# A change to a kernel

A Trainium2 kernel in Tile for eight cores. Each change is traced through the code before it is run; then its result is given, and at the end why.

## The inputs

From the reference program:

~~~python
kernel_name = 'mk_conv_attn_hybrid_d2_conv_nhwc256_r2_672dbb'
~~~

The reference program's inputs, by name, type and shape, before any split over the cores:

~~~text
x: bfloat16 [4, 32, 32, 128]
L0_conv_v_w: bfloat16 [128, 256]
L0_conv_v_b: bfloat16 [256]
L0_conv_qd_w: bfloat16 [128, 144]
L0_conv_qd_b: bfloat16 [144]
L0_conv_qs_w: bfloat16 [128, 72]
L0_conv_qw_w: bfloat16 [128, 72]
L0_conv_qw_b: bfloat16 [72]
L0_conv_out_w: bfloat16 [256, 128]
L0_conv_out_b: bfloat16 [128]
L0_conv_prior: bfloat16 [1, 1, 1, 1, 9, 2]
L0_conv_dscale: bfloat16 [1, 1, 1, 8, 1, 1]
L1_attn_W_x: bfloat16 [256, 128]
L1_attn_b_x: bfloat16 [256]
L1_attn_W_slice: bfloat16 [32, 32]
L1_attn_b_slice: bfloat16 [32]
L1_attn_W_temp: bfloat16 [1, 32]
L1_attn_b_temp: bfloat16 [1]
L1_attn_W_out: bfloat16 [128, 256]
L1_attn_b_out: bfloat16 [128]
L1_ffn_Wr: bfloat16 [128, 8]
L1_ffn_br: bfloat16 [8]
L1_ffn_ln_g: bfloat16 [8, 128]
L1_ffn_ln_b: bfloat16 [8, 128]
L1_ffn_W1: bfloat16 [8, 128, 512]
L1_ffn_b1: bfloat16 [8, 512]
L1_ffn_W2: bfloat16 [8, 512, 128]
L1_ffn_b2: bfloat16 [8, 128]
~~~

## The kernel

This version passes the check below.

~~~python
import numpy as np
import ml_dtypes
import concourse.bass as bass
from concourse import mybir
F32 = mybir.dt.float32
BF = mybir.dt.bfloat16
F16 = mybir.dt.float16
U16 = mybir.dt.uint16
U32 = mybir.dt.uint32
A = mybir.AluOpType
AF = mybir.ActivationFunctionType
AX = mybir.AxisListType
TBL = 1 + 34 * 17
FRONT = 640
MAGIC = 12582912.0
LNL = float(np.log(-np.log(np.float32(1e-6))))
def input_shard_spec():
    return {"x": (("core_a", "core_b"), None, None, None)}
def _consts():
    ident = np.eye(128, dtype=np.float32)
    block = np.kron(np.eye(4), np.ones((32, 32))).astype(np.float32)
    gm = np.kron(np.eye(32), np.full((4, 4), 0.25)).astype(np.float32)
    n = np.arange(512)
    tok = 4 * (n % 128) + n // 128
    selk = np.kron(np.ones((1, 8)), np.eye(9)).astype(np.float32)
    selg = np.kron(np.eye(8), np.ones((1, 9))).astype(np.float32)
    sel = np.zeros((128, 144), np.float32)
    sel[0:9, 0:72] = selk
    sel[0:8, 72:144] = selg
    drop = np.eye(128, dtype=np.float32)
    drop[127] = -1.0
    drop[:, 127] = 0.0
    hot = np.zeros((128, 128), np.float32)
    hot[0, 127] = 1.0
    spr = np.zeros((128, 9, 128), np.float32)
    for cx in range(2):
        for g in range(2):
            for k in range(9):
                spr[cx * 18 + g * 9 + k, k, g * 64 + cx * 32 : g * 64 + cx * 32 + 32] = 1.0
    tbl = np.zeros((2, 2, 512), np.float32)
    for half in range(2):
        tbl[half, 0] = (tok % 32) * 0.5 + 1.0
        tbl[half, 1] = half * 16 + tok // 32 + 1.0
    return (
        np.concatenate([ident, block, sel], 1).astype(ml_dtypes.bfloat16),
        np.concatenate([drop, hot], 1).astype(ml_dtypes.bfloat16),
        spr.astype(ml_dtypes.bfloat16),
        np.eye(72, dtype=np.float16),
        np.concatenate([ident, gm], 1),
        tbl,
    )
class _Ordered:
    on = False
    def __init__(self, tc, eng):
        self._tc, self._eng, self._own = tc, eng, False
    def __getattr__(self, name):
        f = getattr(self._eng, name)
        if not (_Ordered.on or self._own) or name in ("partition_id", "snap"):
            return f
        def call(*a, **k):
            return self._tc.keep_in_program_order(f(*a, **k))
        return call
def kernel(tc, ins, outs):
    nc = tc.nc
    _Ordered.on = False
    V, S, T, Q = (_Ordered(tc, e) for e in (nc.vector, nc.scalar, nc.tensor, nc.sync))
    P = nc.gpsimd
    cbn, dhn, sprn, c16n, c32n, tbln = _consts()
    spr_d = nc.inline_tensor(sprn, name="cst_spr")
    dh_d = nc.inline_tensor(dhn, name="cst_dh")
    cb_d = nc.inline_tensor(cbn, name="cst_bf")
    c16_d = nc.inline_tensor(c16n, name="cst_h")
    c32_d = nc.inline_tensor(c32n, name="cst_f")
    tbl_d = nc.inline_tensor(tbln, name="cst_t")
    groups = [list(range(8))]
    with (
        tc.sbuf_pool(name="sb", bufs=1) as sb,
        tc.sbuf_pool(name="p2", bufs=1) as p2,
        tc.sbuf_pool(name="rot", bufs=2) as rot,
        tc.tile_pool(name="dr", bufs=1, space=bass.MemoryType.DRAM) as dr,
    ):
        p1_open = tc.sbuf_pool(name="p1", bufs=1)
        p1 = p1_open.__enter__()
        ps_open = tc.psum_pool(name="ps", bufs=6)
        psp = ps_open.__enter__()
        cnt = [0]
        K = tc.keep_in_program_order
        def bank(shape, dtype=F32):
            cnt[0] += 1
            return psp.tile(shape, dtype, name=f"pb{cnt[0]}", tag="pb")
        pid_s = nc.sync.partition_id()
        half = nc.sync.snap(pid_s % 2)
        S.preload_act_table_set("sigmoid_and_others")
        pid_v = V.partition_id()
        oth = V.snap((pid_v // 2) * 2 + (1 - pid_v % 2))
        ids = p2.tile([128, 8], BF, name="ids")
        V.memset(ids[:], 0.0)
        scr = p2.tile([128, 8], BF, name="scr")
        V.tensor_copy(out=scr[:, 0:1], in_=ids[:, bass.ds(oth, 1)])
        xs = ins["x"].rearrange("b h w c -> (b h w) c")
        xf = p1.tile([128, 8, 128], BF, name="xf")
        xo = sb.tile([128, 4, 128], BF, name="xo")
        cb = sb.tile([128, 400], BF, name="cb")
        c32 = sb.tile([128, 256], F32, name="c32")
        c16 = sb.tile([72, 72], F16, name="c16")
        tbl = p1.tile([72, 2, 512], F32, name="tbl")
        qdw = p1.tile([128, 144], BF, name="qdw")
        qsw = p1.tile([128, 72], BF, name="qsw")
        qww = p1.tile([128, 72], BF, name="qww")
        vw = p1.tile([128, 256], BF, name="vw")
        prs = p1.tile([9, 2], BF, name="prs")
        dsc = p1.tile([8, 1], BF, name="dsc")
        qb = p1.tile([72, 3], BF, name="qb")
        ows = sb.tile([128, 4, 128], BF, name="ows")
        vbr = p1.tile([8, 32], BF, name="vbr")
        w1 = p2.tile([128, 8, 512], BF, name="w1")
        w2 = sb.tile([128, 8, 4, 128], BF, name="w2")
        nc.sync.dma_start(out=xf[:], in_=xs.rearrange("(p t) c -> p t c", t=8))
        nc.scalar.dma_start(out=cb[:], in_=cb_d[:, :])
        nc.sync.dma_start(
            out=xo[:], in_=xs[bass.ds(half * 512, 512), :].rearrange("(p t) c -> p t c", t=4)
        )
        nc.scalar.dma_start(out=c32[:], in_=c32_d[:, :])
        nc.sync.dma_start(out=qsw[:], in_=ins["L0_conv_qs_w"][:, :])
        nc.sync.dma_start(out=qdw[:], in_=ins["L0_conv_qd_w"][:, :])
        P.dma_start(out=prs[:], in_=ins["L0_conv_prior"].rearrange("a b c d k t -> (a b c d k) t"))
        P.dma_start(out=dsc[:], in_=ins["L0_conv_dscale"].rearrange("a b c g d e -> (a b c g) (d e)"))
        P.dma_start(out=qb[:, 0:2], in_=ins["L0_conv_qd_b"].rearrange("(a b) -> a b", b=2))
        P.dma_start(out=qb[:, 2:3], in_=ins["L0_conv_qw_b"].rearrange("(a b) -> a b", b=1))
        nc.sync.dma_start(out=tbl[:], in_=tbl_d[bass.ds(half, 1), :, :].to_broadcast([72, 2, 512]))
        nc.sync.dma_start(out=qww[:], in_=ins["L0_conv_qw_w"][:, :])
        nc.sync.dma_start(out=c16[:], in_=c16_d[:, :])
        nc.sync.dma_start(out=vw[:], in_=ins["L0_conv_v_w"][:, :])
        P.dma_start(out=vbr[:], in_=ins["L0_conv_v_b"].rearrange("(g c) -> g c", c=32))
        spr = p2.tile([128, 9, 128], BF, name="spr")
        nc.sync.dma_start(out=spr[:], in_=spr_d[:, :, :])
        owd = ins["L0_conv_out_w"].rearrange("(s g c) d -> g c s d", c=32, g=2)
        for q in range(4):
            nc.sync.dma_start(out=ows[q * 32 : q * 32 + 32], in_=owd[q // 2])
        wxn = p2.tile([128, 2, 128], BF, name="wxn")
        nc.sync.dma_start(out=wxn[:], in_=ins["L1_attn_W_x"].rearrange("(a p) c -> p a c", p=128))
        won = p2.tile([128, 256], BF, name="won")
        nc.sync.dma_start(out=won[:], in_=ins["L1_attn_W_out"][:, :])
        wsn = p2.tile([32, 4, 32], BF, name="wsn")
        nc.sync.dma_start(
            out=wsn[:], in_=ins["L1_attn_W_slice"][:, :].unsqueeze(1).to_broadcast([32, 4, 32])
        )
        bvr = p2.tile([4, 128], BF, name="bvr")
        nc.sync.dma_start(out=bvr[0:2], in_=ins["L1_attn_b_x"].rearrange("(a b) -> a b", b=128))
        rep4 = lambda ap: ap.unsqueeze(1).to_broadcast([1, 4, 32])
        nc.sync.dma_start(
            out=bvr[2:3].rearrange("o (r g) -> o r g", g=32),
            in_=rep4(ins["L1_attn_b_slice"].rearrange("(a b) -> a b", a=1)),
        )
        nc.sync.dma_start(
            out=bvr[3:4].rearrange("o (r g) -> o r g", g=32), in_=rep4(ins["L1_attn_W_temp"][:, :])
        )
        btB = p2.tile([128, 1], BF, name="btB")
        nc.sync.dma_start(out=btB[:], in_=ins["L1_attn_b_temp"][:].partition_broadcast(128))
        obr = sb.tile([1, 2, 128], BF, name="obr")
        nc.sync.dma_start(out=obr[:, 0], in_=ins["L0_conv_out_b"].rearrange("(o c) -> o c", o=1))
        nc.sync.dma_start(out=obr[:, 1], in_=ins["L1_attn_b_out"].rearrange("(o c) -> o c", o=1))
        bxB = p2.tile([128, 256], BF, name="bxB")
        nc.sync.dma_start(out=bxB[:], in_=ins["L1_attn_b_x"][:].partition_broadcast(128))
        wr = p2.tile([128, 8], BF, name="wr")
        nc.sync.dma_start(out=wr[:], in_=ins["L1_ffn_Wr"][:, :])
        brB = sb.tile([128, 8], BF, name="brB")
        nc.sync.dma_start(out=brB[:], in_=ins["L1_ffn_br"][:].partition_broadcast(128))
        fv = p2.tile([8, 2, 128], BF, name="fv")
        nc.sync.dma_start(out=fv[:, 0], in_=ins["L1_ffn_ln_g"][:, :])
        nc.sync.dma_start(out=fv[:, 1], in_=ins["L1_ffn_ln_b"][:, :])
        b1r = p2.tile([1, 8, 512], BF, name="b1r")
        nc.sync.dma_start(out=b1r[:], in_=ins["L1_ffn_b1"][:, :].unsqueeze(0))
        dh = p2.tile([128, 256], BF, name="dh")
        nc.sync.dma_start(out=dh[:], in_=dh_d[:, :])
        b2n = sb.tile([8, 128], BF, name="b2n")
        nc.sync.dma_start(out=b2n[:], in_=ins["L1_ffn_b2"][:, :])
        bxr = sb.tile([1, 256], BF, name="bxr")
        nc.sync.dma_start(out=bxr[:], in_=ins["L1_attn_b_x"].rearrange("(o c) -> o c", o=1))
        one = sb.tile([1, 128], BF, name="one")
        P.memset(one[:], 1.0)
        xeb = p2.tile([128, 4, 128], BF, name="xeb")
        P.memset(xeb[:, :, 127:128], 1.0)
        nc.sync.dma_start(out=w1[:], in_=ins["L1_ffn_W1"].rearrange("e c h -> c e h"))
        idb = cb[:, 0:128]
        bm = cb[:, 128:256]
        idf = c32[:, 0:128]
        gm = c32[:, 128:256]
        cen = p2.tile([128, 128], BF, name="cen")
        mh = sb.tile([128, 4], F32, name="mh")
        P.memset(mh[:], -0.5)
        def rsqrt(out, var, eps):
            n = out.shape[-1]
            V.tensor_scalar(out=out, in0=var, scalar1=eps, scalar2=None, op0=A.add)
            P.tensor_tensor(out=out, in0=out, in1=mh[:, 0:n], op=A.pow)
        xT = bank([128, 1024], BF)
        for t in range(8):
            T.transpose(xT[:, t * 128 : t * 128 + 128], xf[:, t], idb)
        xoT = bank([128, 512], BF)
        for t in range(4):
            T.transpose(xoT[:, t * 128 : t * 128 + 128], xo[:, t], idb)
        st = sb.tile([128, 2, 6], F32, name="st")
        for i in range(2):
            V.bn_stats(out=st[:, i], in_=xT[:, i * 512 : i * 512 + 512])
        mv = sb.tile([128, 2], F32, name="mv")
        V.bn_aggr(out=mv[:], in_=st[:])
        m2 = sb.tile([128, 2], F32, name="m2")
        V.tensor_copy(out=m2[:, 0:1], in_=mv[:, 0:1])
        V.scalar_tensor_tensor(
            out=m2[:, 1:2], in0=mv[:, 0:1], scalar=mv[:, 0:1], in1=mv[:, 1:2], op0=A.mult, op1=A.add
        )
        gp = bank([128, 2])
        T.matmul(gp[:], lhsT=gm, rhs=m2[:], start=True, stop=True)
        gs = sb.tile([128, 4], F32, name="gs")
        V.tensor_copy(out=gs[:, 0:2], in_=gp[:])
        V.scalar_tensor_tensor(
            out=gs[:, 2:3], in0=gs[:, 0:1], scalar=gs[:, 0:1], in1=gs[:, 1:2], op0=A.mult, op1=A.subtract
        )
        V.tensor_scalar(out=gs[:, 3:4], in0=gs[:, 2:3], scalar1=-1.0, scalar2=0.0, op0=A.mult, op1=A.max)
        rstd = sb.tile([128, 1], F32, name="rstd")
        rsqrt(rstd[:], gs[:, 3:4], 1e-5)
        nmr = sb.tile([128, 1], F32, name="nmr")
        V.scalar_tensor_tensor(
            out=nmr[:], in0=gs[:, 0:1], scalar=-1.0, in1=rstd[:], op0=A.mult, op1=A.mult
        )
        xno = p1.tile([128, 512], BF, name="xno")
        V.tensor_scalar(out=xno[:], in0=xoT[:], scalar1=rstd[:], scalar2=nmr[:], op0=A.mult, op1=A.add)
        xn = p1.tile([128, 1024], BF, name="xn")
        S.activation(out=xn[:], in_=xT[:], func=AF.Identity, scale=rstd[:], bias=nmr[:])
        selk, selg = cb[0:9, 256:328], cb[0:8, 328:400]
        pvp = bank([72, 4])
        T.matmul(pvp[:, 0:2], lhsT=selk, rhs=prs[:], start=True, stop=True)
        T.matmul(pvp[:, 2:3], lhsT=selg, rhs=dsc[:], start=True, stop=True)
        pvf = sb.tile([72, 4], F32, name="pvf")
        V.tensor_tensor(out=pvf[:, 0:2], in0=pvp[:, 0:2], in1=qb[:, 0:2], op=A.add)
        V.tensor_copy(out=pvf[:, 2:3], in_=pvp[:, 2:3])
        V.tensor_copy(out=pvf[:, 3:4], in_=qb[:, 2:3])
        qdv = qdw[:].rearrange("p (a b) -> p a b", b=2)
        pp = []
        for w_ in (qsw[:], qdv[:, :, 1], qdv[:, :, 0], qww[:]):
            b_ = bank([72, 512])
            T.matmul(b_[:], lhsT=w_, rhs=xno[:], start=True, stop=True)
            pp.append(b_)
        p_s, p_y, p_x, p_w = pp
        ft = lambda nm, dt=F32: p1.tile([72, 2, 256], dt, name=nm)
        sig, wgt = ft("sig"), ft("wgt", BF)
        for th in range(2):
            S.activation(
                out=sig[:, th], in_=p_s[:, th * 256 : th * 256 + 256], func=AF.Sigmoid, bias=pvf[:, 2:3]
            )
        for th in range(2):
            S.activation(
                out=wgt[:, th], in_=p_w[:, th * 256 : th * 256 + 256], func=AF.Identity, bias=pvf[:, 3:4]
            )
        vbp = bank([128, 8])
        for q in range(4):
            T.matmul(
                vbp[q * 32 : q * 32 + 32], lhsT=vbr[:], rhs=idb[0:8, 0:8], start=True, stop=True,
                tile_position=(0, q * 32),
            )
        vb = sb.tile([128, 4], F32, name="vb")
        for gs in range(2):
            V.tensor_copy(
                out=vb[gs * 64 : gs * 64 + 64],
                in_=vbp[gs * 64 : gs * 64 + 64].rearrange("p (s g) -> p s g", g=2)[:, :, gs],
            )
        vt = sb.tile([128, FRONT + 4 * TBL, 2], BF, name="vt")
        P.memset(vt[:].rearrange("p a b -> p (a b)").bitcast(F32), 0.0)
        xn5 = xn[:].rearrange("p (u v y q) -> p v y q u", u=4, v=2, q=4)
        for s_ in range(4):
            vp = bank([128, 32, 16])
            for q in range(4):
                g = 2 * s_ + q // 2
                for r in range(2):
                    T.matmul(
                        vp[q * 32 : q * 32 + 32, r * 16 : r * 16 + 16],
                        lhsT=vw[:, g * 32 : g * 32 + 32],
                        rhs=xn5[:, q % 2, r * 16 : r * 16 + 16],
                        start=True, stop=True, tile_position=(0, q * 32), skip_group_check=True,
                    )
            base = FRONT + s_ * TBL + 1
            row = lambda r: vt[:, base + r * 17 : base + (r + 32) * 17, :].rearrange(
                "p (y x) j -> p y x j", x=17
            )
            S.activation(out=row(1)[:, :, 0:16, 0], in_=vp[:], func=AF.Identity, bias=vb[:, s_ : s_ + 1])
            P.tensor_copy(out=row(0)[:, :, 0:16, 1], in_=row(1)[:, :, 0:16, 0])
        uy, ux, fl, dx = ft("uy"), ft("ux"), ft("fl"), ft("dx")
        ey, ty, ty1, ex, ox = (ft(nm, F16) for nm in ("ey", "ty", "ty1", "ex", "ox"))
        fy, ax, wj0, wj1 = (ft(nm, BF) for nm in ("fy", "ax", "wj0", "wj1"))
        idt = p1.tile([72, 2, 16, 4, 16], F16, name="idt")
        wc = p1.tile([72, 2, 2, 256, 2], BF, name="wc")
        wdr = dr.tile([2, 8, 2, 9, 512], BF, name="wdr")
        w36 = p2.tile([128, 2, 512], BF, name="w36")
        P.memset(w36[:].rearrange("p a b -> p (a b)").bitcast(F32), 0.0)
        idx = sb.tile([128, 2, 4, 9, 16], U16, name="idx")
        w16 = lambda ap: ap.rearrange("p (h l) -> p h l", l=16)
        def prepare_a(th):
            h = lambda t_: t_[:, th]
            for pq, i, u, m in ((p_y, 1, uy, 6.0), (p_x, 0, ux, 3.0)):
                c = slice(th * 256, th * 256 + 256)
                V.scalar_tensor_tensor(
                    out=h(u), in0=pq[:, c], scalar=pvf[:, i : i + 1], in1=h(sig), op0=A.add, op1=A.mult
                )
                V.scalar_tensor_tensor(out=h(u), in0=h(u), scalar=m, in1=tbl[:, i, c], op0=A.mult, op1=A.add)
            V.tensor_scalar(out=h(uy), in0=h(uy), scalar1=0.0, scalar2=33.0, op0=A.max, op1=A.min)
            V.tensor_scalar(out=h(ux), in0=h(ux), scalar1=0.5, scalar2=17.0, op0=A.max, op1=A.min)
            V.tensor_scalar(out=h(fl), in0=h(uy), scalar1=-0.5, scalar2=MAGIC, op0=A.add, op1=A.add)
            V.tensor_scalar(out=h(ex), in0=h(ux), scalar1=MAGIC, scalar2=-MAGIC, op0=A.add, op1=A.add)
            V.tensor_scalar(out=h(ey), in0=h(fl), scalar1=-MAGIC, scalar2=0.0, op0=A.add, op1=A.max)
            V.tensor_tensor(out=h(dx), in0=h(ux), in1=h(ex), op=A.subtract)
            S.activation(out=h(ax), in_=h(dx), func=AF.Abs, scale=2.0)
        def send_weights(th):
            for cx in range(2):
                Q.dma_start(
                    out=w36[cx * 18 : cx * 18 + 18, th],
                    in_=wc[th * 54 : th * 54 + 18, th, cx].rearrange("p a b -> p (a b)"),
                )
            for cx in range(2):
                Q.dma_start(
                    out=wdr[th, :, cx].rearrange("g k n -> g k n"),
                    in_=wc[:, th, cx].rearrange("p a b -> p (a b)"),
                )
        def prepare_b(th):
            h = lambda t_: t_[:, th]
            def weights():
                V.tensor_tensor(out=h(fy), in0=h(uy), in1=h(ey), op=A.subtract)
                V.tensor_tensor(out=h(wj1), in0=h(fy), in1=h(wgt), op=A.mult)
                V.tensor_tensor(out=h(wj0), in0=h(wgt), in1=h(wj1), op=A.subtract)
                wjs = (wj0, wj1)
                for jj in (1, 0):
                    V.tensor_tensor(out=wc[:, th, 1, :, jj], in0=h(ax), in1=h(wjs[jj]), op=A.mult)
                for jj in (1, 0):
                    V.tensor_tensor(out=wc[:, th, 0, :, jj], in0=h(wjs[jj]), in1=wc[:, th, 1, :, jj], op=A.subtract)
            if th == 1:
                weights()
                yield
            V.tensor_scalar(out=h(ty), in0=h(ey), scalar1=17.0, scalar2=None, op0=A.mult)
            V.tensor_scalar(out=h(ty1), in0=h(ey), scalar1=17.0, scalar2=-1.0, op0=A.mult, op1=A.add)
            V.tensor_tensor(out=idt[:, th, :, 0], in0=w16(h(ex)), in1=w16(h(ty)), op=A.add)
            V.scalar_tensor_tensor(out=h(ox), in0=h(dx), scalar=0.0, in1=h(ex), op0=A.is_gt, op1=A.add)
            S.copy(out=idt[:, th, :, 1], in_=idt[:, th, :, 0])
            V.tensor_tensor(out=idt[:, th, :, 2], in0=w16(h(ox)), in1=w16(h(ty1)), op=A.add)
            S.copy(out=idt[:, th, :, 3], in_=idt[:, th, :, 2])
            if th == 0:
                weights()
        def prepare_c(th):
            for h0 in (0, 8):
                ib = bank([128, 8, 4, 2, 9], F16)
                for q in range(8):
                    for gs in range(2):
                        T.transpose(
                            ib[gs * 64 : gs * 64 + 64, q].rearrange("p a b c -> p (a b c)"),
                            idt[:, th, h0 + q].rearrange("p a b -> p (a b)"),
                            c16[:],
                        )
                for gs in range(2):
                    pr = slice(gs * 64, gs * 64 + 64)
                    o_ = idx[pr, th, :, :, h0 : h0 + 8]
                    i_ = ib[pr, :, :, gs, :].rearrange("p h s k -> p s k h")
                    if gs or th:
                        S.copy(out=o_, in_=i_)
                    else:
                        V.tensor_copy(out=o_, in_=i_)
        wreps = {}
        def spread(th, s_, cs=None):
            if (th, s_) in wreps:
                wrep = wreps[th, s_]
            else:
                wreps[th, s_] = wrep = rot.tile([128, 9, 512], BF, name="wrep", bufs=5)
            src = wdr[th, 2 * s_ : 2 * s_ + 2].rearrange("g c k n -> (g c) k n")
            for c in cs if cs is not None else range(3):
                k3 = slice(c * 3, c * 3 + 3)
                Q.dma_start(out=wrep[:, k3], in_=src[:, k3].unsqueeze(1).to_broadcast([4, 32, 3, 512]))
        def spread_pe(th, k):
            wb = bank([128, 512])
            T.matmul(wb[:], lhsT=spr[:, k], rhs=w36[:, th], start=True, stop=True)
            S.copy(out=wreps[th, th * 3][:, k], in_=wb[:])
        prepare_a(0)
        for _ in prepare_b(0):
            pass
        send_weights(0)
        prepare_c(0)
        for o_ in (Q, S, T, V):
            o_._own = True
        spread(0, 0, ())
        for s_ in range(1, 3):
            spread(0, s_)
        wtl = p2.tile([128, 2, 32], BF, name="wtl")
        wsp = bank([128, 36], BF)
        T.transpose(wsp[:, 0:32], wsn[:].rearrange("p a b -> p (a b)"), idb[0:32, 0:32])
        T.transpose(wsp[:, 32:36], bvr[:], idb[0:4, 0:4])
        wtp = bank([128, 4, 128], BF)
        for hf in range(2):
            T.transpose(wtp[:, hf], wxn[:, hf], idb)
            T.transpose(wtp[:, 2 + hf], won[:, hf * 128 : hf * 128 + 128], idb)
        fvp = bank([128, 2, 8], BF)
        for i in range(2):
            T.transpose(fvp[:, i], fv[:, i], idb[0:8, 0:8])
        prepare_a(1)
        wtT = p2.tile([128, 4, 128], BF, name="wtT")
        fvT = p2.tile([128, 2, 8], F32, name="fvT")
        bv = p2.tile([128, 4], BF, name="bv")
        V.tensor_copy(out=bv[:], in_=wsp[:, 32:36])
        wsT = p2.tile([128, 32], BF, name="wsT")
        V.tensor_copy(out=wsT[:], in_=wsp[:, 0:32])
        V.tensor_copy(out=fvT[:], in_=fvp[:])
        bvf = p2.tile([128, 4], F32, name="bvf")
        V.tensor_copy(out=bvf[:, 0:3], in_=bv[:, 1:4])
        V.tensor_copy(out=bvf[:, 3:4], in_=btB[:])
        for k in range(9):
            spread_pe(0, k)
        V.tensor_scalar(out=cen[:], in0=idb, scalar1=-1.0 / 128, scalar2=None, op0=A.add)
        bd = p2.tile([128, 2, 4, 32], BF, name="bd")
        V.tensor_tensor(
            out=bd[:, 0], in0=wsT[:].unsqueeze(1).to_broadcast([128, 4, 32]),
            in1=bm.rearrange("p (a b) -> p a b", b=32), op=A.mult,
        )
        V.tensor_scalar(
            out=bd[:, 1].rearrange("p a b -> p (a b)"), in0=bm, scalar1=bvf[:, 2:3], scalar2=None, op0=A.mult
        )
        b1_ = prepare_b(1)
        next(b1_)
        send_weights(1)
        spread(0, 3)
        spread(1, 3, ())
        wcp = bank([128, 2, 2, 128])
        for hf in range(2):
            for i in range(2):
                T.matmul(
                    wcp[:, hf, i], lhsT=wxn[:, hf], rhs=bd[:, i].rearrange("p a b -> p (a b)"),
                    start=True, stop=True,
                )
        blp = bank([128, 2, 2])
        for i in range(2):
            T.matmul(blp[:, i], lhsT=bd[:, i].rearrange("p a b -> p (a b)"), rhs=bv[:, 0:2], start=True, stop=True)
        wcs = p2.tile([128, 2, 2, 128], BF, name="wcs")
        S.copy(out=wcs[:], in_=wcp[:])
        S.copy(out=wtT[:], in_=wtp[:])
        bl = p2.tile([128, 2, 2], F32, name="bl")
        blx = p2.tile([128, 3, 2], F32, name="blx")
        def biases():
            V.tensor_scalar(out=bl[:, 0], in0=blp[:, 0], scalar1=bvf[:, 1:2], scalar2=-LNL, op0=A.add, op1=A.add)
            V.tensor_scalar(out=bl[:, 1], in0=blp[:, 1], scalar1=bvf[:, 3:4], scalar2=None, op0=A.add)
            for i, (m, a) in enumerate(((-1.0, -0.4), (-1.0, 0.4), (1.0, 0.5))):
                V.tensor_scalar(out=blx[:, i], in0=bl[:, 1], scalar1=m, scalar2=a, op0=A.mult, op1=A.add)
        _Ordered.on = True
        vtu = vt[:].rearrange("p a b -> p (a b)").bitcast(U32)
        def stats(src, nm, ts):
            s6 = sb.tile([128, 4, 6], F32, name="s6" + nm)
            ag = sb.tile([128, 4, 2], F32, name="ag" + nm)
            for t in ts:
                V.bn_stats(out=s6[:, t], in_=src[:, t])
            for t in ts:
                V.bn_aggr(out=ag[:, t], in_=s6[:, t])
            return ag
        gats, accs = {}, {}
        def gather(th, s_):
            gats[th, s_] = G = rot.tile([128, 2304], U32, name="G", bufs=4)
            base = FRONT + s_ * TBL
            ix = idx[:, th, s_].rearrange("p a b -> p (a b)")
            for c in range(3):
                P.indirect_copy(
                    G[:, c * 768 : c * 768 + 768], vtu[:, base : base + TBL], ix[:, c * 48 : c * 48 + 48], True
                )
        def weigh(th, s_, c):
            if s_ == 0 and c == 0:
                accs[th] = acc = psp.tile([128, 2, 128], F32, name=f"acc{th}", tag="acc", bufs=2)
                for t in range(2):
                    T.matmul(
                        acc[:, t], lhsT=one[:], rhs=obr[:, 0], start=(t == 0), stop=False, skip_group_check=True
                    )
                for t in range(2):
                    T.matmul(
                        acc[:, t], lhsT=idb, rhs=xo[:, th * 2 + t], start=False, stop=False, skip_group_check=True
                    )
            gb = gats[th, s_][:].bitcast(BF)
            wf = wreps[th, s_][:].rearrange("p a b -> p (a b)")
            cs = slice(c * 1536, c * 1536 + 1536)
            V.tensor_tensor(out=gb[:, cs], in0=gb[:, cs], in1=wf[:, cs], op=A.mult)
            gj = gb.rearrange("p (n j) -> p n j", j=2)
            for k in range(c * 3, c * 3 + 3):
                for t in range(2):
                    c0 = k * 256 + t * 128
                    for jj in range(2):
                        T.matmul(
                            accs[th][:, t], lhsT=gj[:, c0 : c0 + 128, jj], rhs=ows[:, s_],
                            start=False, stop=(s_ == 3 and k == 8 and jj == 1), skip_group_check=True,
                        )
        def attend(th):
            nm_ = str(th)
            acc = accs[th]
            copy = (lambda o, i: S.copy(out=o, in_=i)) if th == 0 else (lambda o, i: V.tensor_copy(out=o, in_=i))
            ag = stats(acc, "a" + nm_, range(2))
            r1 = sb.tile([128, 2], F32, name="r1" + nm_)
            V.tensor_scalar(out=r1[:], in0=ag[:, 0:2, 1], scalar1=1e-5, scalar2=None, op0=A.add)
            S.activation(out=r1[:], in_=r1[:], func=AF.Ln)
            S.activation(out=r1[:], in_=r1[:], func=AF.Exp, scale=-0.5)
            h2 = slice(th * 2, th * 2 + 2)
            S.copy(out=tt[:, h2], in_=acc[:])
            yield "norm"
            ln = sb.tile([128, 2, 128], BF, name="ln" + nm_)
            for t in range(2):
                V.tensor_scalar(
                    out=ln[:, t], in0=acc[:, t], scalar1=ag[:, t, 0:1], scalar2=r1[:, t : t + 1],
                    op0=A.subtract, op1=A.mult,
                )
            yield "ln"
            lnp = bank([128, 256], BF)
            for t in range(2):
                T.transpose(lnp[:, t * 128 : t * 128 + 128], ln[:, t], idb)
            copy(lnT[:, th], lnp[:])
            yield "lnT"
            tm = [bank([128, 256]) for _ in range(2)]
            lg = [bank([128, 256]) for _ in range(2)]
            for hf in range(2):
                T.matmul(tm[hf][:], lhsT=wcs[:, hf, 1], rhs=lnT[:, th], start=True, stop=True)
            for hf in range(2):
                T.matmul(lg[hf][:], lhsT=wcs[:, hf, 0], rhs=lnT[:, th], start=True, stop=True)
            xpp = bank([128, 2, 256])
            for t in range(2):
                T.matmul(xpp[:, t], lhsT=lnT[:, th, t * 128 : t * 128 + 128], rhs=wxT, start=True, stop=True)
            yield "proj"
            tp = sb.tile([128, 2, 256], F32, name="tp" + nm_)
            lb = sb.tile([128, 2, 256], F32, name="lb" + nm_)
            for hf in range(2):
                h1 = slice(hf, hf + 1)
                V.tensor_scalar(
                    out=tp[:, hf], in0=tm[hf][:], scalar1=blx[:, 0, h1], scalar2=blx[:, 1, h1],
                    op0=A.max, op1=A.min,
                )
            S.activation(out=lb[:, 0], in_=lg[0][:], func=AF.Identity, bias=bl[:, 0, 0:1])
            if th:
                V.tensor_scalar(out=lb[:, 1], in0=lg[1][:], scalar1=bl[:, 0, 1:2], scalar2=None, op0=A.add)
            else:
                S.activation(out=lb[:, 1], in_=lg[1][:], func=AF.Identity, bias=bl[:, 0, 1:2])
            yield "temp"
            for hf in range(2):
                S.activation(out=tp[:, hf], in_=tp[:, hf], func=AF.Ln, bias=blx[:, 2, hf : hf + 1])
            for hf in range(2):
                S.activation(out=tp[:, hf], in_=tp[:, hf], func=AF.Exp, scale=-1.0)
            xp = sb.tile([128, 2, 256], BF, name="xp" + nm_)
            yield "inv"
            z = sb.tile([128, 2, 256], F32, name="z" + nm_)
            zx = zx0 if th == 0 else sb.tile([128, 2], F32, name="zx1")
            for hf in range(2):
                h1 = slice(hf, hf + 1)
                V.tensor_tensor_reduce(
                    out=z[:, hf], in0=lb[:, hf], in1=tp[:, hf], scale=1.0, op0=A.mult, op1=A.max,
                    scalar=-3.0e38 if th == 0 else zx0[:, h1], accum_out=zx[:, h1],
                )
                V.tensor_scalar(out=nmx[:, th, h1], in0=zx[:, h1], scalar1=-1.0, scalar2=None, op0=A.mult)
                S.activation(
                    out=eT[:, th, hf], in_=z[:, hf], func=AF.Exp, bias=nmx[:, th, h1],
                    accum_out=sums[:, th, h1],
                )
            if th == 1:
                df = sb.tile([128, 2], F32, name="df")
                V.tensor_tensor(out=df[:], in0=nmx[:, 1], in1=nmx[:, 0], op=A.subtract)
                S.activation(out=f0[:], in_=df[:], func=AF.Exp)
            V.tensor_tensor(
                out=xp[:], in0=xpp[:], in1=bxB[:].unsqueeze(1).to_broadcast([128, 2, 256]), op=A.add
            )
            yield "exp"
            en = sb.tile([128, 2, 2, 128], BF, name="en" + nm_)
            for hf in range(2):
                enp = bank([128, 2, 128], BF)
                for t in range(2):
                    T.transpose(enp[:, t], eT[:, th, hf, t * 128 : t * 128 + 128], idb)
                copy(en[:, hf], enp[:])
            yield "en"
            ebd = sb.tile([128, 2, 128], BF, name="ebd" + nm_)
            m2p, etps = [], []
            for hf in range(2):
                c = slice(hf * 128, hf * 128 + 128)
                etp = bank([128, 128])
                for t in range(2):
                    T.matmul(etp[:], lhsT=xp[:, t, c], rhs=en[:, hf, t], start=(t == 0), stop=(t == 1))
                etps.append(etp)
                if th:
                    V.tensor_tensor(out=ebd[:, hf], in0=etp[:], in1=bm, op=A.mult)
            if th == 0:
                yield "et"
                for hf in range(2):
                    V.tensor_tensor(out=ebd[:, hf], in0=etps[hf][:], in1=bm, op=A.mult)
                yield "ebd"
            for hf in range(2):
                m2p.append(bank([128, 128]))
                T.matmul(m2p[hf][:], lhsT=ebd[:, hf], rhs=wtT[:, 2 + hf], start=True, stop=True)
                if th == 0:
                    S.copy(out=m20[:, hf], in_=m2p[hf][:])
            if th == 0:
                return
            V.tensor_tensor(out=sums[:, 0], in0=sums[:, 0], in1=f0[:], op=A.mult)
            V.tensor_copy(out=own[:, 0, 0], in_=nmx[:, 1])
            V.tensor_tensor(out=own[:, 0, 1], in0=sums[:, 0], in1=sums[:, 1], op=A.add)
            for hf in range(2):
                V.scalar_tensor_tensor(
                    out=msg[:, hf * 128 : hf * 128 + 128].bitcast(BF), in0=m20[:, hf],
                    scalar=f0[:, hf : hf + 1], in1=m2p[hf][:], op0=A.mult, op1=A.add,
                )
            V.tensor_copy(
                out=msg[:, 256:264].bitcast(F32), in_=own[:, 0].rearrange("p a b -> p (a b)")
            )
        for s_ in range(4):
            gather(0, s_)
        for c in range(3):
            weigh(0, 0, c)
            next(b1_, None)
        biases()
        p1_open.__exit__(None, None, None)
        late_open = tc.sbuf_pool(name="late", bufs=1, reuse_waits="tile")
        sb = late_open.__enter__()
        tt = sb.tile([128, 4, 128], F32, name="tt")
        lnT = sb.tile([128, 2, 256], BF, name="lnT")
        eT = sb.tile([128, 2, 2, 256], BF, name="eT")
        nmx = sb.tile([128, 2, 2], F32, name="nmx")
        sums = sb.tile([128, 2, 2], F32, name="sums")
        m20 = sb.tile([128, 2, 128], F32, name="m20")
        f0 = sb.tile([128, 2], F32, name="f0")
        zx0 = sb.tile([128, 2], F32, name="zx0")
        own = sb.tile([128, 2, 2, 2], F32, name="own")
        msg = sb.tile([128, 264], U16, name="msg")
        ae = p2.tile([128, 8, 128], BF, name="ae")
        w1s = p2.tile([128, 8, 4, 128], BF, name="w1s")
        for e in range(8):
            S.activation(out=ae[:, e], in_=dh[:, 0:128], func=AF.Copy, scale=fvT[:, 0, e : e + 1])
        S.copy(out=ae[:, :, 127], in_=fvT[:, 1])
        wps = {}
        def first_pe(e):
            wps[e] = wp = bank([128, 512])
            T.matmul(wp[:], lhsT=ae[:, e], rhs=w1[:, e], start=True, stop=False)
            T.matmul(wp[:], lhsT=dh[0:1, 128:256], rhs=b1r[:, e], start=False, stop=True)
        def first_out(e):
            S.copy(out=w1s[:, e], in_=wps[e][:].rearrange("p (h k) -> p k h", k=4))
        def first(e):
            first_pe(e)
            first_out(e)
        S.preload_act_table_set("natural_log_exp_and_others")
        for i in range(9):
            weigh(0, 1 + i // 3, i % 3)
            if i == 0:
                prepare_c(1)
            if 4 <= i < 7:
                for k in range(2 * i - 8, 2 * i - 6):
                    spread_pe(1, k)
        for s_ in range(3):
            spread(1, s_)
        spread(1, 3, (2,))
        wxT = wtT[:, 0:2].rearrange("p a b -> p (a b)")
        for s_ in range(4):
            gather(1, s_)
        a0 = attend(0)
        for i in range(12):
            weigh(1, i // 3, i % 3)
            if 3 <= i < 6:
                next(a0)
            if i == 6:
                next(a0)
            if i == 11:
                next(a0)
                next(a0)
        Q.dma_start(out=w2[:], in_=ins["L1_ffn_W2"].rearrange("e (p k) d -> p e k d", k=4))
        a1 = attend(1)
        for w, to in (
            (a0, "exp"), (a1, "norm"), (a0, "en"), (a1, "ln"), (a1, "lnT"), (a1, "proj"), (a0, "et"),
            (a1, "temp"), (a1, "inv"), (a0, "ebd"), (a1, "exp"), (a0, None), (a1, "en"), (a1, None),
        ):
            assert next(w, None) == to
            if w is a1 and to == "norm":
                for e in range(3):
                    first_pe(e)
                first_out(0)
                first_out(1)
            if w is a0 and to == "en":
                first_out(2)
            if w is a1 and to == "inv":
                first_pe(3)
                first_pe(4)
            if w is a0 and to is None:
                first_out(3)
                first_out(4)
        hi = sb.tile([128, 2, 4, 128], BF, name="hi")
        for h2 in (slice(0, 2), slice(2, 4)):
            P.tensor_copy(out=hi[:, 0, h2], in_=tt[:, h2])
            P.tensor_tensor(out=hi[:, 1, h2], in0=tt[:, h2], in1=hi[:, 0, h2], op=A.subtract)
        every = sb.tile([128, 8, 264], U16, name="every")
        with tc.collective(replica_groups=groups, shared_outs=[every[:]], sems=1) as cc:
            (recv,) = cc.sems
            cc.remote_dma_broadcast_einops(every[:], msg[:], remote_sem=recv, repeat="R p f -> S p R f")
            for e in range(5, 8):
                first(e)
            wrp = bank([128, 8])
            T.matmul(wrp[:], lhsT=cen[:], rhs=wr[:], start=True, stop=True)
            wrf = p2.tile([128, 8], F32, name="wrf")
            S.copy(out=wrf[:], in_=wrp[:])
            aps = [bank([128, 2, 128]) for _ in range(2)]
            for th in (1, 0):
                for t in range(2):
                    T.matmul(
                        aps[th][:, t], lhsT=one[:], rhs=obr[:, 1], start=(t == 0), stop=False, skip_group_check=True
                    )
                for i in range(2):
                    for t in range(2):
                        T.matmul(
                            aps[th][:, t], lhsT=idb, rhs=hi[:, i, th * 2 + t], start=False, stop=False,
                            skip_group_check=True,
                        )
            cc.wait_inc(recv, 16, acquire=[every[:]])
        peer = sb.tile([128, 256], U16, name="peer")
        slot = every[:, bass.ds(oth, 1), 0:256].rearrange("p o f -> p (o f)")
        pv = every[:].bitcast(F32)[:, bass.ds(oth, 1), 128:132].rearrange("p o f -> p (o f)")
        mm = sb.tile([128, 2], F32, name="mm")
        ff = sb.tile([128, 2, 2], F32, name="ff")
        V.tensor_tensor(out=mm[:], in0=own[:, 0, 0], in1=pv[:, 0:2], op=A.min)
        V.tensor_tensor(out=ff[:, 0], in0=mm[:], in1=own[:, 0, 0], op=A.subtract)
        V.tensor_tensor(out=ff[:, 1], in0=mm[:], in1=pv[:, 0:2], op=A.subtract)
        S.activation(out=ff[:], in_=ff[:], func=AF.Exp)
        V.tensor_copy(out=peer[:], in_=slot)
        ss = sb.tile([128, 2, 2], F32, name="ss")
        V.tensor_tensor(out=ss[:, 1], in0=pv[:, 2:4], in1=ff[:, 1], op=A.mult)
        V.tensor_tensor(out=ss[:, 0], in0=own[:, 0, 1], in1=ff[:, 0], op=A.mult)
        fo = sb.tile([128, 2, 2], F32, name="fo")
        sm = sb.tile([128, 2], F32, name="sm")
        V.tensor_tensor(out=sm[:], in0=ss[:, 0], in1=ss[:, 1], op=A.add)
        V.tensor_tensor(out=fo[:], in0=ff[:], in1=ff[:, 0:1].to_broadcast([128, 2, 2]), op=A.mult)
        cf = sb.tile([128, 2], F32, name="cf")
        V.scalar_tensor_tensor(
            out=cf[:], in0=sm[:], scalar=1.0 + 1e-5, in1=sm[:], op0=A.mult, op1=A.mult
        )
        V.reciprocal(out=cf[:], in_=cf[:])
        V.tensor_tensor(out=fo[:], in0=fo[:], in1=cf[:].unsqueeze(1).to_broadcast([128, 2, 2]), op=A.mult)
        r2 = sb.tile([128, 2, 2, 128], BF, name="r2")
        ra = sb.tile([128, 2, 128], F32, name="ra")
        S.activation(out=ra[:, 1], in_=peer[:, 128:256].bitcast(BF), func=AF.Identity, scale=fo[:, 1, 1:2])
        V.tensor_scalar(
            out=ra[:, 0], in0=peer[:, 0:128].bitcast(BF), scalar1=fo[:, 1, 0:1], scalar2=None, op0=A.mult
        )
        for hf in range(2):
            c = slice(hf * 128, hf * 128 + 128)
            V.scalar_tensor_tensor(
                out=r2[:, 1, hf], in0=msg[:, c].bitcast(BF), scalar=fo[:, 0, hf : hf + 1], in1=ra[:, hf],
                op0=A.mult, op1=A.add,
            )
            S.activation(out=r2[:, 0, hf], in_=r2[:, 1, hf], func=AF.Identity, scale=f0[:, hf : hf + 1])
        t2 = sb.tile([128, 4, 128], F32, name="t2")
        qv = sb.tile([128, 2, 4], F32, name="qv")
        q2 = sb.tile([128, 4], F32, name="q2")
        s6 = sb.tile([128, 4, 6], F32, name="s6b")
        bg = sb.tile([128, 4, 2], F32, name="agb")
        for th in (1, 0):
            for t in range(2):
                for hf in range(2):
                    T.matmul(
                        aps[th][:, t], lhsT=eT[:, th, hf, t * 128 : t * 128 + 128], rhs=r2[:, th, hf],
                        start=False, stop=(hf == 1), skip_group_check=True,
                    )
        xef = sb.tile([128, 512], F32, name="xef")
        rps = sb.tile([128, 4, 8], F32, name="rps")
        rp = bank([128, 2, 8])
        def route(th):
            S.copy(out=t2[:, th * 2 : th * 2 + 2], in_=aps[th][:])
            xep = bank([128, 256])
            for t in range(2):
                T.transpose(xep[:, t * 128 : t * 128 + 128], t2[:, th * 2 + t], idf)
            S.copy(out=xef[:, th * 256 : th * 256 + 256], in_=xep[:])
        def route_out(rp, th):
            for t in range(2):
                c = th * 256 + t * 128
                T.matmul(rp[:, t], lhsT=xef[:, c : c + 128], rhs=wrf[:], start=True, stop=True)
        for th in (1, 0):
            ap_ = aps[th]
            h2 = slice(th * 2, th * 2 + 2)
            for t in range(th * 2, th * 2 + 2):
                V.bn_stats(out=s6[:, t], in_=ap_[:, t - th * 2])
            route(th)
            if th == 1:
                route_out(rp, 1)
            for t in range(th * 2, th * 2 + 2):
                V.bn_aggr(out=bg[:, t], in_=s6[:, t])
            V.tensor_scalar(
                out=qv[:, 1, h2], in0=bg[:, h2, 1], scalar1=1.0 + 1e-5, scalar2=1e-10, op0=A.mult, op1=A.add
            )
            S.activation(out=q2[:, h2], in_=qv[:, 1, h2], func=AF.Ln)
            S.activation(out=q2[:, h2], in_=q2[:, h2], func=AF.Exp, scale=-0.5)
        S.preload_act_table_set("gelu_and_others")
        S.copy(out=rps[:, 2:4], in_=rp[:])
        for t in (2, 3, 0, 1):
            V.tensor_scalar(
                out=xeb[:, t, 0:127], in0=t2[:, t, 0:127], scalar1=bg[:, t, 0:1], scalar2=q2[:, t : t + 1],
                op0=A.subtract, op1=A.mult,
            )
        xeT = sb.tile([128, 512], BF, name="xeT")
        for th in (1, 0):
            xbp = bank([128, 256], BF)
            for t in range(2):
                T.transpose(xbp[:, t * 128 : t * 128 + 128], xeb[:, th * 2 + t], idb)
            V.tensor_copy(out=xeT[:, th * 256 : th * 256 + 256], in_=xbp[:])
        P.tensor_scalar(out=qv[:, 0], in0=bg[:, :, 1], scalar1=1e-5, scalar2=None, op0=A.add)
        P.tensor_tensor(out=qv[:, 0], in0=qv[:, 0], in1=mh[:], op=A.pow)
        ps_open.__exit__(None, None, None)
        psf_open = tc.psum_pool(name="psf", bufs=2, reuse_waits="tile")
        psf = psf_open.__enter__()
        hTs, yps = {}, {}
        def up(e, k):
            if k == 0:
                hTs[e] = rot.tile([128, 4, 512], BF, name="hT", bufs=4)
            hp = psf.tile([128, 2, 512], F32, name="hp")
            for i in range(2):
                T.matmul(hp[:, i], lhsT=w1s[:, e, 2 * k + i], rhs=xeT[:], start=True, stop=True)
            S.activation(out=hTs[e][:, 2 * k : 2 * k + 2], in_=hp[:], func=AF.Gelu)
        acc_in = [t2]
        def down(e, kh):
            if kh == 0:
                yps[e] = psf.tile([128, 4, 128], F32, name="yp")
            for k in range(2 * kh, 2 * kh + 2):
                for t in range(4):
                    T.matmul(
                        yps[e][:, t], lhsT=hTs[e][:, k, t * 128 : t * 128 + 128], rhs=w2[:, e, k],
                        start=(k == 0 and t == 0), stop=(k == 3), skip_group_check=True,
                    )
        def gate(e):
            yp = yps[e]
            o = res
            for t in range(4):
                V.scalar_tensor_tensor(
                    out=o[:, t], in0=yp[:, t], scalar=gw[:, t, e : e + 1],
                    in1=acc_in[0][:, t], op0=A.mult, op1=A.add,
                )
            acc_in[0] = o
        res = sb.tile([128, 4, 128], F32, name="res")
        gw = sb.tile([128, 4, 8], F32, name="gw")
        gwb = sb.tile([128, 4, 8], BF, name="gwb")
        def router():
            rl = sb.tile([128, 4, 8], F32, name="rl")
            mx = sb.tile([128, 4, 8], F32, name="mx")
            V.tensor_tensor(out=rl[:], in0=rps[:], in1=qv[:, 0].unsqueeze(2).to_broadcast([128, 4, 8]), op=A.mult)
            V.tensor_tensor(out=rl[:], in0=rl[:], in1=brB[:].unsqueeze(1).to_broadcast([128, 4, 8]), op=A.add)
            for t in range(4):
                V.max(out=mx[:, t], in_=rl[:, t])
            ms = sb.tile([128, 4], F32, name="ms")
            V.tensor_tensor(out=ms[:], in0=mx[:, :, 0], in1=mx[:, :, 1], op=A.add)
            re = sb.tile([128, 4, 8], F32, name="re")
            for t in range(4):
                V.tensor_scalar(
                    out=re[:, t], in0=rl[:, t], scalar1=2.0, scalar2=ms[:, t : t + 1], op0=A.mult, op1=A.subtract
                )
            rk = sb.tile([128, 4, 8], F32, name="rk")
            V.tensor_tensor(out=rk[:], in0=rl[:], in1=mx[:, :, 1:2].to_broadcast([128, 4, 8]), op=A.is_ge)
            S.activation(out=re[:], in_=re[:], func=AF.Tanh, scale=0.5)
            V.tensor_scalar(out=re[:], in0=re[:], scalar1=0.5, scalar2=0.5, op0=A.mult, op1=A.add)
            V.tensor_tensor(out=gw[:], in0=re[:], in1=rk[:], op=A.mult)
            V.tensor_copy(out=gwb[:], in_=gw[:])
        def biases2():
            gtp = psf.tile([8, 4, 128], BF, name="gtp", tag="m")
            for t in range(4):
                T.transpose(gtp[:, t], gwb[:, t], idb)
            gwT = sb.tile([8, 4, 128], BF, name="gwT")
            V.tensor_copy(out=gwT[:], in_=gtp[:])
            return gwT
        fins = [sb.tile([128, 2, 128], BF, name=f"fin{h}") for h in range(2)]
        def up_half(e, h):
            hTs[e, h] = hT = rot.tile([128, 4, 256], BF, name="hTh", tag="hT", bufs=4)
            hp = psf.tile([128, 4, 256], F32, name="hph", tag="hp")
            for k in range(4):
                T.matmul(
                    hp[:, k], lhsT=w1s[:, e, k], rhs=xeT[:, h * 256 : h * 256 + 256],
                    start=(k % 2 == 0), stop=True, skip_group_check=True,
                )
            S.activation(out=hT[:], in_=hp[:], func=AF.Gelu)
        def down_half(e, h):
            hT = hTs[e, h]
            yp = psf.tile([128, 2, 128], F32, name="yph", tag="yp")
            for k in range(4):
                for t in range(2):
                    T.matmul(
                        yp[:, t], lhsT=hT[:, k, t * 128 : t * 128 + 128], rhs=w2[:, e, k],
                        start=(k == 0 and t == 0), stop=(k == 3), skip_group_check=True,
                    )
            for t in range(2):
                V.scalar_tensor_tensor(
                    out=(res[:, h * 2 + t] if e == 6 else fins[h][:, t]), in0=yp[:, t],
                    scalar=gw[:, h * 2 + t, e : e + 1], in1=res[:, h * 2 + t], op0=A.mult, op1=A.add,
                )
        ups = [(e, k) for e in range(6) for k in range(2)] + [(6, 0), (7, 0), (6, 1), (7, 1)]
        def do_up(i):
            if i < len(ups):
                e, k = ups[i]
                (up if e < 6 else up_half)(e, k)
        do_up(0)
        do_up(1)
        for i, (e, k) in enumerate(ups):
            do_up(i + 2)
            if i == 0:
                rp0 = psf.tile([128, 2, 8], F32, name="rp0", tag="m")
                route_out(rp0, 0)
                V.tensor_copy(out=rps[:, 0:2], in_=rp0[:])
                router()
            if i == 5:
                gwT = biases2()
            if e >= 6:
                down_half(e, k)
                continue
            down(e, k)
            if i == 7:
                b2p = psf.tile([128, 4, 128], F32, name="b2p", tag="m")
                for t in range(4):
                    T.matmul(b2p[:, t], lhsT=gwT[:, t], rhs=b2n[:], start=True, stop=True)
                V.tensor_tensor(out=res[:], in0=b2p[:], in1=res[:], op=A.add)
            if k == 1:
                gate(e)
        _Ordered.on = False
        for o_ in (Q, S, T, V):
            o_._own = False
        allo = [rot.tile([128, 8, 256], BF, name=f"allo{h}", tag="G", bufs=4) for h in range(2)]
        with tc.collective(replica_groups=groups, shared_outs=[a_[:] for a_ in allo], sems=2) as cc:
            for h in range(2):
                cc.remote_dma_broadcast_einops(
                    allo[h][:], fins[h][:].rearrange("p a b -> p (a b)"), remote_sem=cc.sems[h],
                    repeat="R p f -> S p R f",
                )
            for h in range(2):
                cc.wait_inc(cc.sems[h], 16, acquire=[allo[h][:]])
        od = outs[0][:, :, :, :].rearrange("b h w c -> (b h w) c").rearrange("(r p t) c -> p r (t c)", p=128, t=4)
        for h in range(2):
            for eng, q in ((nc.sync, 0), (nc.scalar, 4)):
                eng.dma_start(out=od[:, q : q + 4, h * 256 : h * 256 + 256], in_=allo[h][:, q : q + 4])
        late_open.__exit__(None, None, None)
        psf_open.__exit__(None, None, None)
~~~

## The check

Each version is built for the chip and then run in the instruction-level simulator with its race detector on. The run must end, and the outputs must be finite and agree with the reference within bounds. A version can fail by a data race, a semaphore race, a deadlock, NaN or inf, wrong values, a read of memory that it has not written, or a refusal by the build. The simulator fills memory that was never written with NaN and refuses most reads of bytes that still belong to an earlier tile. Tile gives a tile its slot at its first write; tiles of one tag take their slots in the order in which the code first writes them, while other ready work may be reordered; a deadlock over slots is found when the kernel is built.

## Change 1, to the kernel above

~~~diff
--- before.py
+++ after.py
@@ -755,26 +755,16 @@
                         start=False, stop=(hf == 1), skip_group_check=True,
                     )
         xef = sb.tile([128, 512], F32, name="xef")
-        rps = sb.tile([128, 4, 8], F32, name="rps")
-        rp = bank([128, 2, 8])
-        def route(th):
-            S.copy(out=t2[:, th * 2 : th * 2 + 2], in_=aps[th][:])
-            xep = bank([128, 256])
-            for t in range(2):
-                T.transpose(xep[:, t * 128 : t * 128 + 128], t2[:, th * 2 + t], idf)
-            S.copy(out=xef[:, th * 256 : th * 256 + 256], in_=xep[:])
-        def route_out(rp, th):
-            for t in range(2):
-                c = th * 256 + t * 128
-                T.matmul(rp[:, t], lhsT=xef[:, c : c + 128], rhs=wrf[:], start=True, stop=True)
+        xeps = {}
         for th in (1, 0):
             ap_ = aps[th]
             h2 = slice(th * 2, th * 2 + 2)
             for t in range(th * 2, th * 2 + 2):
                 V.bn_stats(out=s6[:, t], in_=ap_[:, t - th * 2])
-            route(th)
-            if th == 1:
-                route_out(rp, 1)
+            S.copy(out=t2[:, h2], in_=ap_[:])
+            xeps[th] = bank([128, 256])
+            for t in range(2):
+                T.transpose(xeps[th][:, t * 128 : t * 128 + 128], t2[:, th * 2 + t], idf)
             for t in range(th * 2, th * 2 + 2):
                 V.bn_aggr(out=bg[:, t], in_=s6[:, t])
             V.tensor_scalar(
@@ -783,7 +773,8 @@
             S.activation(out=q2[:, h2], in_=qv[:, 1, h2], func=AF.Ln)
             S.activation(out=q2[:, h2], in_=q2[:, h2], func=AF.Exp, scale=-0.5)
         S.preload_act_table_set("gelu_and_others")
-        S.copy(out=rps[:, 2:4], in_=rp[:])
+        for th in (1, 0):
+            S.copy(out=xef[:, th * 256 : th * 256 + 256], in_=xeps[th][:])
         for t in (2, 3, 0, 1):
             V.tensor_scalar(
                 out=xeb[:, t, 0:127], in0=t2[:, t, 0:127], scalar1=bg[:, t, 0:1], scalar2=q2[:, t : t + 1],
@@ -830,10 +821,10 @@
         res = sb.tile([128, 4, 128], F32, name="res")
         gw = sb.tile([128, 4, 8], F32, name="gw")
         gwb = sb.tile([128, 4, 8], BF, name="gwb")
-        def router():
+        def router(rp):
             rl = sb.tile([128, 4, 8], F32, name="rl")
             mx = sb.tile([128, 4, 8], F32, name="mx")
-            V.tensor_tensor(out=rl[:], in0=rps[:], in1=qv[:, 0].unsqueeze(2).to_broadcast([128, 4, 8]), op=A.mult)
+            V.tensor_tensor(out=rl[:], in0=rp[:], in1=qv[:, 0].unsqueeze(2).to_broadcast([128, 4, 8]), op=A.mult)
             V.tensor_tensor(out=rl[:], in0=rl[:], in1=brB[:].unsqueeze(1).to_broadcast([128, 4, 8]), op=A.add)
             for t in range(4):
                 V.max(out=mx[:, t], in_=rl[:, t])
@@ -846,6 +837,7 @@
                 )
             rk = sb.tile([128, 4, 8], F32, name="rk")
             V.tensor_tensor(out=rk[:], in0=rl[:], in1=mx[:, :, 1:2].to_broadcast([128, 4, 8]), op=A.is_ge)
+            yield
             S.activation(out=re[:], in_=re[:], func=AF.Tanh, scale=0.5)
             V.tensor_scalar(out=re[:], in0=re[:], scalar1=0.5, scalar2=0.5, op0=A.mult, op1=A.add)
             V.tensor_tensor(out=gw[:], in0=re[:], in1=rk[:], op=A.mult)
@@ -891,10 +883,13 @@
         for i, (e, k) in enumerate(ups):
             do_up(i + 2)
             if i == 0:
-                rp0 = psf.tile([128, 2, 8], F32, name="rp0", tag="m")
-                route_out(rp0, 0)
-                V.tensor_copy(out=rps[:, 0:2], in_=rp0[:])
-                router()
+                rp = psf.tile([128, 4, 8], F32, name="rp", tag="m")
+                for t in range(4):
+                    T.matmul(rp[:, t], lhsT=xef[:, t * 128 : t * 128 + 128], rhs=wrf[:], start=True, stop=True)
+                rt = router(rp)
+                next(rt)
+            if i == 2:
+                next(rt, None)
             if i == 5:
                 gwT = biases2()
             if e >= 6:
~~~

### Trace

1. The diff, hunk by hunk.
 - Hunk 1: removes `rps`, `rp = bank([128, 2, 8])`, `route` and `route_out`. Adds `xeps`, two tiles of tag "pb" in the `ps` pool, with the copy of `aps[th]` into `t2` and the fp32 transposes now inline.
 - Hunk 2: replaces the copy of `rp` into `rps[:, 2:4]` by two copies from `xeps` into `xef`, after the gelu table preload.
 - Hunk 3: `router` takes `rp` and reads PSUM instead of `rps`.
 - Hunk 4: a `yield` before the Tanh makes `router` a generator.
 - Hunk 5: one `[128, 4, 8]` tile of tag "m" replaces `rp0`, with four matmuls. `next(rt)` runs at i = 0 and `next(rt, None)` at i = 2. This moves the writes of `gw` and `gwb`.

2. Hunk 1, slots of "pb". The pool has bufs=6, and tag "acc" takes two more banks. By then `aps[0]` and `aps[1]` hold two slots. Earlier tiles `wps[5..7]` and `wrp` have their readers issued before (`first_out`, and `S.copy(out=wrf[:], in_=wrp[:])`). Can `xeps[1]` and `xeps[0]`, both kept open, starve the two `xbp` tiles? Even counted all together, two `aps`, two `xeps` and two `xbp` are six of six. Each earlier tile's release depends only on earlier ACT or DVE work. The `xeps` transposes wait for `S.copy(out=t2[:, h2], in_=ap_[:])`, which waits for `aps` matmuls issued earlier. No cycle appears.

3. Hunk 1, operands. `xeps[th]` is `[128, 256]` F32, 1 KiB per partition, inside one 2 KiB bank. The transpose takes F32 `t2` and F32 `idf`, with F32 output. First trip th = 1 transposes `t2[:, 2]` and `t2[:, 3]`; last trip th = 0 transposes `t2[:, 0]` and `t2[:, 1]`. Each is written by the copy directly before it in the same trip. Both transposes share a bank but use disjoint columns, and nothing accumulates, so clearing the written-bits costs nothing. This closes.

4. Hunk 2. `S.copy(out=xef[:, th * 256 : ...], in_=xeps[th][:])` for th = 1 then 0 writes columns 256 to 511, then 0 to 255, which together fill all 512. Is a Copy after the gelu preload legal? The Trainium skill's ScalarE page says cheap functions such as copy and identity sit in every set. The copies come before `ps_open.__exit__`, so Tile has these readers on record when the `psf` pool takes over the banks with `reuse_waits="tile"`. This closes.

5. Are there leftover uses of removed names? `rps` was read only in `router` and written by the copy of `rp` and the copy of `rp0`; all three are replaced. `route(th)`, `route_out(rp, 1)` and `route_out(rp0, 0)` are all gone. No stale name remains.

6. Hunk 5, PSUM space. Tag "hp" is `[128, 2, 512]` F32, 4 KiB, two banks times two slots, giving four banks. "yp" is one bank times two, and "m" is one bank times two. The total is 8 of 8. The new `rp` is 128 bytes per partition in one bank. Tag "m" still has three tiles in order: `rp`, `gtp`, `b2p`. The third waits for `rp`'s reader, the first `tensor_tensor` of `router`, issued at i = 0. No starvation.

7. Hunk 5, matmuls. For t = 0 to 3 the output is `rp[:, t]`, 8 columns each, with `start=True, stop=True`. Does a later start destroy an earlier result? The skill's PSUM page says only the bits are cleared over the bank, not the data, and no later matmul accumulates onto these columns. `lhsT=xef[:, t * 128 : ...]` is F32 written in step 4, and `wrf` is F32 written in the collective block. The block t matches `t2[:, t]`, so `rp[:, t]` carries token block t as `rps[:, t]` did.

8. Hunk 3. `V.tensor_tensor(out=rl[:], in0=rp[:], in1=qv[:, 0]...)` has one PSUM input and one SBUF input. The skill's PSUM page allows VectorE at most one tensor input from PSUM. Shapes are `[128, 4, 8]` on both sides. `qv[:, 0]` is written by the two GpSimd instructions before the `psf` pool opens. This closes.

9. Hunk 4, the generator. The first `next(rt)` runs through `rk` and stops at `yield`. Not yet issued are the Tanh, the affine, `V.tensor_tensor(out=gw[:], ...)` and `V.tensor_copy(out=gwb[:], in_=gw[:])`. These are issued only at i == 2. `re` and `rk` are separate tiles in a bufs=1 pool under their own names, so their contents survive the gap.

10. Who reads `gw`, and when? `ups` starts (0,0), (0,1), (1,0), (1,1). Trips by hand:
 - i = 0: e = 0, k = 0. `do_up(2)`, the `rp` matmuls, `next(rt)`, `down(0, 0)`. k is 0, so no `gate`.
 - i = 1: e = 0, k = 1. `do_up(3)`, no router step, `down(0, 1)`. Then `if k == 1: gate(e)` calls `gate(0)`.
 - i = 2: e = 1, k = 0. `do_up(4)`, then `next(rt, None)` writes `gw` and `gwb`.
 `gate(0)` issues `V.scalar_tensor_tensor(out=o[:, t], in0=yp[:, t], scalar=gw[:, t, e : e + 1], ...)` for t = 0 to 3 at i = 1, one trip before the only write of `gw`.

11. Does any earlier line fill `gw`? Its only other earlier mention is the declaration `gw = sb.tile([128, 4, 8], F32, name="gw")`, which writes nothing. There is no memset. Could reordering place the write first? The reads are traced before the write, so any dependency runs from read to write. `_Ordered.on = True` also keeps the V instructions in program order. The read therefore precedes the write on every schedule. A tile gets its slot at its first write, so at this read `gw` has no written bytes at all.

12. Remaining places. `biases2()` at i = 5 reads `gwb`, written at i = 2, and is sound. `gate(1)` at i = 3 reads a written `gw`. At i = 7 `b2p` is added to `res` as before. The mid-loop Tanh depends only on `re`. None of these is a second fault.

13. Weighing. The PSUM slots, operands and bank reuse close. The certain fault is `gate(0)` reading `gw` before any instruction writes it. If the read were let through, the fill would turn `res` into NaN, but the check counts a read of unwritten memory on its own and that is met at the access itself, before any output. The forecast is a failure by a read of never-written memory, with NaN as the less likely label.

Verdict before the run: it reads memory that it has not written, or goes out of bounds (chance of passing: 2 in 100).

### Result

The version read memory that it had not written, or went out of bounds.

~~~text
concourse.bass_interp.WorkerFailure: Worker process crashed during simulation: 1 (exit code 1), 2 (exit code 1), 3 (exit code 1), 4 (exit code 1), 5 (exit code 1), 6 (exit code 1), 7 (exit code 1), 8 (exit code 1)
Worker 1 raised RuntimeError: Attempt to read data for sbuf tensor gw_1259 (id: 153) accessed memory that's uninitialized
(The other workers' errors are in this exception's `raised`, and on stderr.)
~~~

## Trying a fix

Step 10 found this fault: the message's uninitialized sbuf tensor `gw_1259` is the tile `gw`, read by `gate(0)` at i = 1. `if i == 2:` set it off. The repair must resume `router` before that gate while keeping the split, so i == 1 suffices.

~~~diff
--- before.py
+++ after.py
@@ -889,5 +889,5 @@
                 rt = router(rp)
                 next(rt)
-            if i == 2:
+            if i == 1:
                 next(rt, None)
             if i == 5:
~~~

At i = 1 `do_up(3)` comes first, then the Tanh and the writes of `gw` and `gwb`, then `down(0, 1)` and `gate(0)`. Every read of `gw` now follows its write, and `gwb` is ready for i = 5. The Tanh waits only for `re`, so no slot cycle appears. The remaining risk is a fault hidden in the six "pb" banks or in the merged `rp` tile, whose counts closed in the trace. Chance of passing: 93 in 100.

The patched version passed the check.

The run confirms that, with the tail of `router` issued at i = 1, the check passes; the version was not run on a chip. The patch cures the fault and keeps the `yield`. It gives up one trip of the gap between the two halves of `router`. "The Tanh waits only for `re`" is too narrow: `_Ordered.on = True` also keeps it behind the earlier ScalarE instructions, the Gelu of `do_up(3)` among them.

## Why change 1 failed

Tile derives a dependency from the order in which the code issues the accesses, so it does not make a read issued before the sole write of its tile wait for it. In the kernel before the change, `router()` ran whole at i = 0, so its tail came before `gate(0)`.

A chip would be harmed: the code has the gate multiply `yp` by whatever bytes lie in that slot, giving wrong values in `res` (not run).

The trace in hindsight. The forecast was right. Steps 10 and 11 decided it, and both hold. Step 13's choice of the read itself over a later NaN is settled by the message, which stops at the access.

Step 12's finding on `gate(1)` still holds, since the patched version writes `gw` one trip earlier. Its sentence that the mid-loop Tanh depends only on `re` is too narrow, as in the try: program order also holds the Tanh behind the earlier ScalarE instructions. Its pass, with the new PSUM use kept, settles for the check the doubt in step 2 about six "pb" slots and the bank count in step 6.

To carry over. When a helper is split with `yield` and its tail moves to a later loop trip, list every reader of what the tail writes and check by hand that none that needs the new value is issued before the tail.
